# A change to a kernel

A Trainium2 kernel in raw Bass. Each change is traced through the code before it is run; then its result is given, and at the end why.

## The inputs

From the reference program:

~~~python
kernel_name = 'mk_rec_standalone_d1_rec_r8_3a41ec'
~~~

The reference program's inputs, by name, type and shape:

~~~text
r_x: float32 [512, 32, 128]
r_noise: float32 [512, 32, 8]
L0_rec_ln1_w: float32 [128]
L0_rec_ln1_b: float32 [128]
L0_rec_ln2_w: float32 [128]
L0_rec_ln2_b: float32 [128]
L0_rec_Wq: float32 [4, 128, 32]
L0_rec_Wk: float32 [4, 128, 32]
L0_rec_Wv: float32 [4, 128, 32]
L0_rec_Wo: float32 [128, 128]
L0_rec_bo: float32 [128]
L0_rec_Wr: float32 [128, 8]
L0_rec_br: float32 [8]
L0_rec_Wn: float32 [128, 8]
L0_rec_bn: float32 [8]
L0_rec_Wsk: float32 [128, 1]
L0_rec_bsk: float32 [1]
L0_rec_W1: float32 [8, 128, 512]
L0_rec_b1: float32 [8, 512]
L0_rec_W2: float32 [8, 512, 128]
L0_rec_b2: float32 [8, 128]
~~~

## The kernel

This version passes the check below. Parts that the changes do not touch are left out, as marked.

~~~python
from contextlib import ExitStack
import concourse.bass as bass
from concourse import mybir
ALU = mybir.AluOpType
ACT = mybir.ActivationFunctionType
AX = mybir.AxisListType
F32 = mybir.dt.float32
F32R = mybir.dt.float32r
BF16 = mybir.dt.bfloat16
U32 = mybir.dt.uint32
P = 128
EPS = 1e-5
NEG = -1e30
def wait(eng, sem, value):
    if not (isinstance(value, int) and value <= 0):
        eng.wait_ge(sem, value)
def build(nc, x, noise, ln1_w, ln1_b, ln2_w, ln2_b, Wq, Wk, Wv, Wo, bo, Wr, br, Wn, bn, Wsk, bsk,
          W1, b1, W2, b2, out):
    B, T, C = x.shape
    H, _, HS = Wq.shape
    E, _, HF = W1.shape
    K = 2
    N = B * T
    J = 4
    G = J * P
    NG = N // G
    NB = P // T
    CH = HF // P
    MG = K * N // G + E
    ER = N + G
    RW = 132
    LW = 96
    NL = 2 * E + 1
    FAR = 1 << 24
    BLANKS = 5
    SCALE = float(C) ** -0.5
    assert C == P and HS == 32 and T == 32 and H * HS == C and NG % 4 == 0 and MG % 4 == 0
    xt = x.rearrange("b t c -> (b t) c").rearrange("(n p) c -> p n c", p=P)
    noise_t = noise.rearrange("b t e -> (b t) e").rearrange("(n p) e -> p n e", p=P)
    out_t = out.rearrange("b t c -> (b t) c").rearrange("(n p) c -> p n c", p=P)
    rows = nc.dram_tensor("expert_rows", [E * ER + BLANKS * G, RW], F32, kind="Internal").ap()
    results = nc.dram_tensor("expert_results", [K * N, C], F32, kind="Internal").ap()
    results_t = results.rearrange("(k n p) c -> p k n c", k=K, p=P)
    wsplit1 = nc.dram_tensor("split_weights1", [E * P, 2 * HF + CH], F32, kind="Internal").ap()
    wsplit2 = nc.dram_tensor("split_weights2", [E * P, 2 * HF + 1], F32, kind="Internal").ap()
    ctx = ExitStack()
    with ctx:
        def sb(name, shape, dt=F32):
            return ctx.enter_context(nc.sbuf_tensor(name, shape, dt))
        def sem(name):
            return ctx.enter_context(nc.semaphore(name))
        ident = sb("ident", [P, P])
        before = sb("before", [P, P], BF16)
        ones = sb("ones", [P, P], BF16)
        zeros = sb("zeros", [P, P])
        filler = sb("filler", [P, 2 * P], BF16)
        causal = sb("causal", [P, T])
        in_batch = sb("in_batch", [P, NB, T])
# ... lines 59 to 68 left out
        one = sb("one", [P, 1])
        xres = sb("xres", [P, N // P, C])
        noise_sb = sb("noise_sb", [P, N // P, E])
        gates = sb("gates", [P, N // P, K])
        keep = sb("keep", [P, N // P])
        gdiff = sb("gdiff", [P, N // P])
        gexp = sb("gexp", [P, N // P])
        gden = sb("gden", [P, N // P])
        gfirst = sb("gfirst", [P, N // P])
        gsecond = sb("gsecond", [P, N // P])
        fill = sb("fill", [P, E])
        stats = sb("stats", [P, 2, J, 6])
        moments = sb("moments", [P, 2, J, 2])
# ... lines 82 to 88 left out
        z1 = sb("z1", [P, 2, J, C])
        z2 = sb("z2", [P, 2, J, C])
# ... lines 91 to 111 left out
        top = sb("top", [P, J, 8])
# ... lines 113 to 121 left out
        token = sb("token", [P, K, J])
        pay = sb("pay", [P, 2, K, J, RW])
# ... lines 124 to 128 left out
        ends = sb("ends", [P, E])
# ... lines 130 to 144 left out
        blank = sb("blank", [P, J, RW])
# ... lines 146 to 155 left out
        hhi = sb("hhi", [P, CH, G], F32R)
        hlo = sb("hlo", [P, CH, G], F32R)
        yT = sb("yT", [C, G])
        yin = [hhi[:, 0:K], hhi[:, K:2 * K], hlo[:, 0:K], hlo[:, K:2 * K]]
        yin = [y.rearrange("p k (j c) -> p k j c", c=C).bitcast(F32) for y in yin]
        half = z1
        fin = z2
        xg = [pay[:, i // 2, i % 2] for i in range(4)]
        yrow = [(z1, z2)[i // 2][:, i % 2] for i in range(4)]
        ps = ctx.enter_context(nc.psum_tensor("ps", [P, 8, 512], F32))
# ... lines 166 to 182 left out
        s_blank_word = sem("blank_word")
        s_blank_out = sem("blank_out")
        s_pay_zeroed = sem("pay_zeroed")
# ... lines 186 to 210 left out
        s_x1_made = sem("x1_made")
# ... lines 212 to 215 left out
        s_route = sem("route")
# ... lines 217 to 224 left out
        s_table = sem("table")
        s_fill_u = sem("fill_u")
        s_gate_exp = sem("gate_exp")
        s_gate = sem("gate")
        s_pads_out = sem("pads_out")
        s_zeros_set = sem("zeros_set")
        s_results_zeroed = sem("results_zeroed")
        s_e_in0 = sem("e_in0")
        s_e_in1 = sem("e_in1")
        s_e_in2 = sem("e_in2")
# ... lines 235 to 243 left out
        s_words_kept = sem("words_kept")
# ... lines 245 to 255 left out
        s_yrow_copied = sem("yrow_copied")
        s_res_out0 = sem("res_out0")
        s_res_out1 = sem("res_out1")
        s_res_out2 = sem("res_out2")
        s_res_out3 = sem("res_out3")
        s_f_in0 = sem("f_in0")
        s_f_in1 = sem("f_in1")
        s_f_in2 = sem("f_in2")
        s_f_in3 = sem("f_in3")
        s_f_half = sem("f_half")
        s_f_made = sem("f_made")
        s_f_out0 = sem("f_out0")
        s_f_out1 = sem("f_out1")
        x_in, sent = [s_x_in0, s_x_in1], [s_sent0, s_sent1]
        w1_in, w2_in = [s_w1_in0, s_w1_in1, s_w1_in2, s_w1_in3], [s_w2_in0, s_w2_in1, s_w2_in2, s_w2_in3]
        e_in = [s_e_in0, s_e_in1, s_e_in2, s_e_in3]
        res_out = [s_res_out0, s_res_out1, s_res_out2, s_res_out3]
        f_in, f_out = [s_f_in0, s_f_in1, s_f_in2, s_f_in3], [s_f_out0, s_f_out1]
        Y_BANKS = (4, 7)
        NORM = 7
        ROUTE = 18
        SENT = 16 * K * J
        CONSTS = 16 * 11
        TABLE = 16
        pay_u = pay[:].bitcast(U32)
        blank_u = blank[:].bitcast(U32)
        def pair(n, par, per):
            if isinstance(n, int):
                return (n // 2) * per
            return n * (per // 2) - par * (per // 2)
        def quad(n, slot, per):
            if isinstance(n, int):
                return (n // 4) * per
            return n * (per // 4) - slot * (per // 4)
        def blocks(eng, body):
            eng.wait_ge(s_table, TABLE)
            used = eng.value_load(blocks_more[0:1, 0:1], min_val=0, max_val=MG - 4) + 4
            for i in range(4):
                body(i, i)
            with eng.Fori(4, MG - 3, 4) as i:
                with eng.If(i < used):
                    for d in range(4):
                        body(i + d, d)
            return used
        def tiles(a, n):
            return a[:, bass.ds(n * J, J), :]
        def tile(a, n, j):
            return a[:, bass.ds(n * J + j, 1), :]
        def pipeline(eng, step):
            for t in range(-2, 5):
                step(t, t % 2)
            with eng.Fori(5, NG - 4, 2) as t:
                step(t, 1)
                step(t + 1, 0)
            for t in range(NG - 3, NG + 3):
                step(t, t % 2)
        def apart(eng, *waits):
            known = [(q, v if isinstance(v, int) else eng.to_reg(v)) for q, v in waits]
            if not all(isinstance(v, int) for _, v in known):
                eng.wait_ge(s_pool_consts, 1)
            for q, v in known:
                wait(eng, q, v)
        def live(n):
            return not isinstance(n, int) or 0 <= n < NG
        def splits(t):
            at = {**{e - 2: e for e in range(4)}, **{NG - 7 + e: e for e in range(4, E)}}
            return at.get(t) if isinstance(t, int) else None
        def has(i):
            return not isinstance(i, int) or i >= 0
        def upto(n):
            return min(n, NG) if isinstance(n, int) else n
        block = ctx.enter_context(nc.Block())
        @block.sync
        def _(sp):
            def load_x(n, par):
                apart(sp, (s_z1, n - 1))
                sp.dma_start(tiles(xres, n), xt[:, bass.ds(n * J, J), :]).then_inc(x_in[par], 16)
            def zero_results(n):
                sp.dma_start(results[bass.ds(n * K * G, K * G), :].rearrange("(p r) c -> p r c", p=P),
                             zeros[:].unsqueeze(1).to_broadcast([P, K * J, C])).then_inc(s_results_zeroed, 16)
            load_x(0, 0)
            load_x(1, 1)
            sp.dma_start(norm1[:, 0:1], ln1_w.unsqueeze(1)).then_inc(s_consts_in, 16)
            sp.dma_start(norm1[:, 1:2], ln1_b.unsqueeze(1)).then_inc(s_consts_in, 16)
            sp.dma_start(norm2[:, 0:1], ln2_w.unsqueeze(1)).then_inc(s_consts_in, 16)
            sp.dma_start(norm2[:, 1:2], ln2_b.unsqueeze(1)).then_inc(s_consts_in, 16)
            sp.dma_start(wq[:], Wq.rearrange("h c s -> c h s")).then_inc(s_consts_in, 16)
            sp.dma_start(wk[:], Wk.rearrange("h c s -> c h s")).then_inc(s_consts_in, 16)
# ... lines 344 to 351 left out
            sp.dma_start(brouter[:, E:2 * E], bn.partition_broadcast(P)).then_inc(s_biases_in, 16)
            sp.dma_start(brouter[:, 2 * E:NL], bsk.partition_broadcast(P)).then_inc(s_biases_in, 16)
            sp.dma_start(noise_sb[:], noise_t).then_inc(s_noise_in, 16)
            sp.wait_ge(s_zeros_set, 1)
            with sp.Fori(2, NG - 1, 2) as n:
                load_x(n, 0)
                zero_results(n)
                load_x(n + 1, 1)
                zero_results(n + 1)
            zero_results(0)
            zero_results(1)
            with nc.allow_non_contiguous_dma(reason="a few KB of biases"):
                for e in range(E):
                    sp.dma_start(bias_t[:, e, 0:CH], b1[e].rearrange("(k p) -> p k", p=P)).then_inc(s_biases_in, 16)
                    sp.dma_start(bias_t[:, e, CH:CH + 1], b2[e].unsqueeze(1)).then_inc(s_biases_in, 16)
            sp.wait_ge(s_biases_in, 16 * (4 + 2 * E))
            with nc.allow_non_contiguous_dma(reason="a few KB of biases"):
                sp.dma_start(wsplit1.rearrange("(e p) w -> p e w", p=P)[:, :, 2 * HF:],
                             bias_t[:, :, 0:CH]).then_inc(s_bias_out, 16)
                sp.dma_start(wsplit2.rearrange("(e p) w -> p e w", p=P)[:, :, 2 * HF:],
                             bias_t[:, :, CH:CH + 1]).then_inc(s_bias_out, 16)
            sp.wait_ge(s_blank_word, 1)
            for e in range(BLANKS):
                sp.dma_start(rows[E * ER + e * G:E * ER + (e + 1) * G, :].rearrange("(p j) c -> p j c", j=J),
                             blank[:]).then_inc(s_blank_out, 16)
            sp.wait_ge(s_fill_u, 1)
            for e in range(E):
                first = sp.value_load(fill_u[0:1, e:e + 1], min_val=0, max_val=E * ER - G)
                sp.dma_start(rows[bass.ds(first, G), :].rearrange("(p j) c -> p j c", j=J),
                             blank[:]).then_inc(s_pads_out, 16)
            sp.wait_ge(s_blank_out, 16 * BLANKS)
            sp.wait_ge(s_pads_out, 16 * E)
# ... lines 384 to 386 left out
            for q in sent:
                sp.wait_ge(q, SENT * NG // 2)
            def load_block(i, slot):
                row = sp.value_load(rows_at[0:1, bass.ds(i, 1)], min_val=0, max_val=E * ER + (BLANKS - 1) * G)
                at = sp.value_load(weights_at[0:1, bass.ds(i, 1)], min_val=0, max_val=(E - 1) * P)
                apart(sp, (s_x32_made, i - 3),
                          (s_words_kept, i - 3))
                sp.dma_start(xg[slot], rows[bass.ds(row, G), :].rearrange("(p j) c -> p j c", j=J)
                             ).then_inc(e_in[slot], 16)
                apart(sp, (s_yT_made, i - 3))
                sp.dma_start(w1x[:, slot].bitcast(F32), wsplit1[bass.ds(at, P), :]).then_inc(w1_in[slot], 16)
                sp.dma_start(w2x[:, slot].bitcast(F32), wsplit2[bass.ds(at, P), :]).then_inc(w2_in[slot], 16)
            load_block(0, 0)
            used = blocks(sp, lambda i, slot: load_block(i + 1, (slot + 1) % 4))
            apart(sp, *[(q, used * (16 * J // 4)) for q in res_out])
            def load_results(n, slot):
                apart(sp, (s_f_made, n - 3))
                for k in range(K):
                    sp.dma_start(yin[slot][:, k], results_t[:, k, bass.ds(n * J, J), :]).then_inc(f_in[slot], 16)
            for n in range(4):
                load_results(n, n)
            with sp.Fori(4, NG - 3, 4) as n:
                for d in range(4):
                    load_results(n + d, d)
        @block.tensor
        def _(pe):
            def transposes(to, of, ready):
                for j in range(J):
                    m = nc.tensor.transpose(to[:, j * P:(j + 1) * P], of[:, j], ident[:])
                m.then_inc(ready, 1)
            def keep_clock(times):
                for _ in range(times):
                    nc.tensor.matmul(ps[:, 0, 2 * P:4 * P], ones[:], filler[:], start=True, stop=True)
# ... lines 420 to 505 left out
            def rows_in(i, slot):
                pe.wait_ge(e_in[slot], quad(i, slot, 16) + 16)
                wait(pe, s_x32_made, i)
                transposes(ps[:, 5, :], xg[slot][:, :, 0:C], s_xgT_made)
            def rows_out(i):
                wait(pe, s_yT_made, i + 1)
                wait(pe, s_yrow_copied, i)
                transposes(ps[:, 6, :], yT[:].rearrange("c (j p) -> c j p", j=J), s_yrow_made)
            def first_layer(i, slot, c):
                par = slot % 2
                w_hi = w1x[:, slot, c * P:(c + 1) * P]
                w_lo = w1x[:, slot, HF + c * P:HF + (c + 1) * P]
                if c == 0:
                    pe.wait_ge(s_x_lo, i + 1)
                    pe.wait_ge(w1_in[slot], quad(i, slot, 16) + 16)
                wait(pe, s_h_hi, (i - 1) * CH + c + 1)
                nc.tensor.matmul(ps[:, c, :], w_hi, xhi[:, par], start=True, stop=False)
                nc.tensor.matmul(ps[:, c, :], w_hi, xlo[:, par], start=False, stop=False)
                nc.tensor.matmul(ps[:, c, :], w_lo, xhi[:, par], start=False, stop=True).then_inc(s_h_made, 1)
            def second_layer(i, slot, c):
                w_hi = w2x[:, slot, c * P:(c + 1) * P]
                w_lo = w2x[:, slot, HF + c * P:HF + (c + 1) * P]
                if c == 0:
                    pe.wait_ge(w2_in[slot], quad(i, slot, 16) + 16)
                    wait(pe, s_yT_made, i - 1)
                pe.wait_ge(s_h_lo, i * CH + c + 1)
                bank = Y_BANKS[slot % 2]
                nc.tensor.matmul(ps[:, bank, :], w_hi, hhi[:, c], start=(c == 0), stop=False)
                nc.tensor.matmul(ps[:, bank, :], w_lo, hhi[:, c], start=False, stop=False)
                nc.tensor.matmul(ps[:, bank, :], w_hi, hlo[:, c], start=False, stop=(c == CH - 1)).then_inc(s_y_part, 1)
            def experts(i, slot):
                for c in range(CH):
                    if has(i - 1):
                        second_layer(i - 1, (slot - 1) % 4, c)
                    first_layer(i, slot, c)
                    if c == 0 and has(i - 2):
                        rows_out(i - 2)
                    if c == 1:
                        rows_in(i + 1, (slot + 1) % 4)
# ... lines 545 to 555 left out
        def _(act):
            raw = wraw[:].rearrange("p (w f) -> p w f", w=2)
            def load_raw(e):
                act.dma_start(wraw[:, 0:HF], W1[e]).then_inc(s_raw_in, 16)
                act.dma_start(wraw[:, HF:2 * HF].rearrange("p (k c) -> p k c", c=C),
                              W2[e].rearrange("(k p) c -> p k c", p=P)).then_inc(s_raw_in, 16)
            def norm_rows(z, which, n):
                for j in range(J):
                    m = nc.scalar.activation(z[:, j:j + 1], tile(xres, n, j), ACT.Identity,
                                             bias=shift[:, which, j:j + 1], scale=rstd[:, which, j:j + 1])
                return m
            def step(t, par):
# ... lines 568 to 634 left out
                if live(n):
                    wait(act, sent[par], pair(n, par, SENT))
                    nc.scalar.activation(pay[:, par, :, :, 0:C], z2[:, par].unsqueeze(1).to_broadcast([P, K, J, C]),
                                         ACT.Copy).then_inc(s_pay_made, 1)
# ... lines 639 to 645 left out
            act.wait_ge(s_consts_in, CONSTS)
            act.wait_ge(s_pool_consts, 1)
            pipeline(nc.scalar, step)
            act.wait_ge(s_route, NG * ROUTE)
            nc.scalar.activation(gexp[:], gdiff[:], ACT.Exp).then_inc(s_gate_exp, 1)
            def affine_rows(i):
                act.wait_ge(s_xgT_made, i + 1)
                wait(act, s_x_lo, i)
                nc.scalar.activation(x32[:], ps[:, 5, :], ACT.Identity, bias=norm2[:, 1:2],
                                     scale=norm2[:, 0:1]).then_inc(s_x32_made, 1)
            def experts(i, slot):
                for c in range(CH):
                    act.wait_ge(s_h_made, i * CH + c + 1)
                    wait(act, s_h_lo, i * CH + c - 1)
                    b1_c = w1x[:, slot, 2 * HF + c:2 * HF + c + 1].bitcast(F32)
                    nc.scalar.activation(h32[:, c % 2], ps[:, c, :], ACT.Relu, bias=b1_c).then_inc(s_h32_made, 1)
                    wait(act, s_y_part, (i - 1) * CH + c + 1)
                    nc.scalar.activation(hhi[:, c], ps[:, c, :], ACT.Relu, bias=b1_c).then_inc(s_h_hi, 1)
                    if c == 1:
                        affine_rows(i + 1)
            affine_rows(0)
            blocks(nc.scalar, experts)
            def store(n, par):
                act.wait_ge(s_f_made, n + 1)
                act.dma_start(out_t[:, bass.ds(n * J, J), :], fin[:, par]).then_inc(f_out[par], 16)
            with nc.scalar.Fori(0, NG - 1, 2) as n:
                store(n, 0)
                store(n + 1, 1)
            for q in f_out:
                act.wait_ge(q, 16 * NG // 2)
        @block.vector
        def _(dve):
            ev = nc.vector
            def step(t, par):
# ... lines 680 to 684 left out
                if live(n):
                    dve.wait_ge(s_wo_made, n + 1)
                    dve.wait_ge(s_bo_added, n + 1)
                    ev.tensor_tensor(tiles(xres, n), ps[:, 4, :].rearrange("p (j c) -> p j c", j=J), tiles(xres, n),
                                     ALU.add).then_inc(s_x1_made, 1)
                if norms:
                    if live(t + 2):
# ... lines 692 to 745 left out
                if live(n):
                    zn = logit[:, :, E:2 * E]
                    dve.wait_ge(s_noise_log, n + 1)
                    if isinstance(n, int) and n == 0:
                        dve.wait_ge(s_noise_in, 16)
                    ev.scalar_tensor_tensor(spl[:], zn, 0.0, nlog[:], ALU.max, ALU.add).then_inc(s_route, 1)
                    dve.wait_ge(s_route, n * ROUTE + 4)
                    ev.tensor_tensor(nsp[:], spl[:], tiles(noise_sb, n), ALU.mult).then_inc(s_route, 1)
                    dve.wait_ge(s_route, n * ROUTE + 5)
                    ev.tensor_tensor(noisy[:], nsp[:], logit[:, :, 0:E], ALU.add).then_inc(s_route, 1)
                    apart(dve, (s_route, n * ROUTE + 6))
                    for j in range(J):
# ... lines 758 to 760 left out
                    for j in range(J):
                        m = ev.max_index(top_i[:, j], top[:, j], noisy[:, j])
                    m.then_inc(s_route, 1)
                    ev.tensor_tensor(gdiff[:, bass.ds(n * J, J)], top[:, :, 1], top[:, :, 0],
                                     ALU.subtract).then_inc(s_route, 1)
                    dve.wait_ge(s_route, n * ROUTE + 8)
                    ev.scalar_tensor_tensor(top_f[:], top_i[:, :, 0:K].rearrange("p j k -> p k j"), 1.0,
                                            keep[:, bass.ds(n * J, J)].unsqueeze(1).to_broadcast([P, K, J]),
                                            ALU.add, ALU.mult).then_inc(s_route, 1)
                    dve.wait_ge(s_route, n * ROUTE + 10)
                    ev.tensor_tensor(hot[:].rearrange("p k j e -> p (k j) e"),
                                     top_f[:].rearrange("p k j -> p (k j)").unsqueeze(2).to_broadcast([P, K * J, E]),
                                     expert_no[:].unsqueeze(1).to_broadcast([P, K * J, E]),
                                     ALU.is_equal).then_inc(s_route, 1)
                    dve.wait_ge(s_route, n * ROUTE + 11)
                    wait(dve, s_rank_made, n)
                    ev.tensor_tensor(hot_any[:], hot[:, 0], hot[:, 1], ALU.add).then_inc(s_route, 1)
                    ev.tensor_scalar(far[:], keep[:, bass.ds(n * J, J)], -float(FAR), float(FAR), ALU.mult,
                                     ALU.add).then_inc(s_route, 1)
                n = t
                if live(n):
# ... lines 782 to 787 left out
                if live(n):
# ... lines 789 to 800 left out
                    ev.tensor_tensor(rows_of[:, odd].rearrange("p (k j) -> p k j", k=K),
                                     row_sum[:].rearrange("p (k j) -> p k j", k=K),
                                     far[:].unsqueeze(1).to_broadcast([P, K, J]), ALU.add).then_inc(s_route, 1)
                n = t
                if live(n):
# ... lines 806 to 810 left out
                if e is not None:
                    dve.wait_ge(s_cut_high, e + 1)
                    ev.tensor_tensor(wcut[:, :, HF:2 * HF], wraw[:].rearrange("p (w f) -> p w f", w=2),
                                     wcut[:, :, 0:HF].bitcast(F32), ALU.subtract).then_inc(s_cut_low, 1)
            dve.wait_ge(s_pool_consts, 1)
            ev.tensor_reduce(causal[:], in_batch[:].rearrange("p b u -> p u b"), AX.X, ALU.add).then_inc(s_causal_made, 1)
            dve.wait_ge(s_causal_made, 1)
            dve.wait_ge(s_biases_in, 16 * 4)
            pipeline(nc.vector, step)
            dve.wait_ge(s_route, NG * ROUTE)
            ev.tensor_copy(fill_u[:], fill[:]).then_inc(s_fill_u, 1)
            ev.tensor_tensor(count[:], fill[:], region_no[:], ALU.subtract).then_inc(s_table, 1)
            dve.wait_ge(s_table, 1)
            ev.tensor_tensor(over[:], count[:].unsqueeze(2).to_broadcast([P, E, NG]),
                             steps512[:].unsqueeze(1).to_broadcast([P, E, NG]), ALU.is_gt).then_inc(s_table, 1)
            dve.wait_ge(s_table, 2)
            ev.tensor_reduce(blocks_of[:], over[:], AX.X, ALU.add).then_inc(s_table, 1)
            dve.wait_ge(s_table, 3)
            ev.tensor_tensor(ends3[:], below[:], blocks_of[:].unsqueeze(1).to_broadcast([P, E, E]),
                             ALU.mult).then_inc(s_table, 1)
            dve.wait_ge(s_table, 4)
            ev.tensor_reduce(ends[:], ends3[:], AX.X, ALU.add).then_inc(s_table, 1)
            ev.tensor_scalar(jump[:], blocks_of[:], float(-G), float(ER), ALU.mult, ALU.add).then_inc(s_table, 1)
            dve.wait_ge(s_table, 6)
# ... lines 835 to 840 left out
            dve.wait_ge(s_table, 9)
            ev.tensor_reduce(row_part[:], past_jump[:], AX.X, ALU.add).then_inc(s_table, 1)
            ev.tensor_scalar(weights_at[:], exp_f[:], float(E - 1), float(P), ALU.min, ALU.mult).then_inc(s_table, 1)
            dve.wait_ge(s_table, 11)
            ev.scalar_tensor_tensor(rows_at[:], block_no[:], float(G), row_part[:], ALU.mult,
                                    ALU.add).then_inc(s_table, 1)
            ev.tensor_tensor(fours_used[:], fours[:], ends[:, E - 1:E].to_broadcast([P, MG // 4]),
                             ALU.is_lt).then_inc(s_table, 1)
            dve.wait_ge(s_table, 13)
            ev.tensor_reduce(fours_sum[:], fours_used[:], AX.X, ALU.add).then_inc(s_table, 1)
            dve.wait_ge(s_table, 14)
            ev.tensor_scalar(fours_sum[:], fours_sum[:], 1.0, 4.0, ALU.max, ALU.mult).then_inc(s_table, 1)
            dve.wait_ge(s_table, 15)
            ev.tensor_scalar(blocks_more[:], fours_sum[:], -4.0, None, ALU.add).then_inc(s_table, 1)
            dve.wait_ge(s_gate_exp, 1)
            ev.tensor_scalar(gden[:], gexp[:], 1.0, None, ALU.add).then_inc(s_gate, 1)
            dve.wait_ge(s_gate, 1)
            ev.reciprocal(gfirst[:], gden[:]).then_inc(s_gate, 1)
            dve.wait_ge(s_gate, 2)
            ev.tensor_tensor(gates[:, :, 0], gfirst[:], keep[:], ALU.mult).then_inc(s_gate, 1)
            ev.tensor_tensor(gsecond[:], gexp[:], gfirst[:], ALU.mult).then_inc(s_gate, 1)
            dve.wait_ge(s_gate, 4)
            ev.tensor_tensor(gates[:, :, 1], gsecond[:], keep[:], ALU.mult).then_inc(s_gate, 1)
            dve.wait_ge(s_gate, 5)
            def split_rows(i, par):
                dve.wait_ge(s_x32_made, i + 1)
                wait(dve, s_h_made, (i - 1) * CH)
                ev.tensor_copy(xhi[:, par], x32[:]).then_inc(s_x_hi, 1)
                dve.wait_ge(s_x_hi, i + 1)
                ev.tensor_tensor(xlo[:, par], x32[:], xhi[:, par].bitcast(F32), ALU.subtract).then_inc(s_x_lo, 1)
            def copy_yT(i, slot):
                dve.wait_ge(s_y_part, (i + 1) * CH)
                wait(dve, s_yrow_made, i)
                ev.tensor_scalar(yT[:], ps[:, Y_BANKS[slot % 2], :], w2x[:, slot, 2 * HF:2 * HF + 1].bitcast(F32), None,
                                 ALU.add).then_inc(s_yT_made, 1)
            def copy_rows(i, slot):
                dve.wait_ge(s_yrow_made, i + 1)
                wait(dve, res_out[slot], quad(i, slot, 16 * J))
                ev.tensor_copy(yrow[slot].rearrange("p j c -> p (j c)"), ps[:, 6, :]).then_inc(s_yrow_copied, 1)
            def keep_words(i, slot):
                dve.wait_ge(e_in[slot], quad(i, slot, 16) + 16)
                wait(dve, res_out[slot], quad(i, slot, 16 * J))
                ev.tensor_copy(words[:, slot], xg[slot][:, :, C].bitcast(U32)).then_inc(s_words_kept, 1)
            def experts(i, slot):
                par = slot % 2
                for c in range(CH):
                    if c == 3 and has(i - 1):
                        copy_yT(i - 1, (slot - 1) % 4)
                    dve.wait_ge(s_h_hi, i * CH + c + 1)
                    wait(dve, s_y_part, (i - 1) * CH + c + 1)
                    ev.tensor_tensor(hlo[:, c], h32[:, c % 2], hhi[:, c].bitcast(F32), ALU.subtract).then_inc(s_h_lo, 1)
                    if c == 0 and has(i - 2):
                        copy_rows(i - 2, (slot - 2) % 4)
                    if c == 1:
                        split_rows(i + 1, 1 - par)
                keep_words(i + 1, (slot + 1) % 4)
            split_rows(0, 0)
            keep_words(0, 0)
            used = blocks(nc.vector, experts)
            copy_rows(used - 2, 2)
            copy_yT(used - 1, 3)
            copy_rows(used - 1, 3)
            def combine(n, slot):
                par = slot % 2
                dve.wait_ge(f_in[slot], quad(n, slot, 16 * K) + 16 * K)
                for j in range(J):
                    m = ev.scalar_tensor_tensor(half[:, par, j:j + 1], yin[slot][:, 0, j:j + 1],
                                                tile(gates, n, j)[:, 0, 0:1], tile(xres, n, j), ALU.mult, ALU.add)
                m.then_inc(s_f_half, 1)
                dve.wait_ge(s_f_half, n + 1)
                wait(dve, f_out[par], pair(n, par, 16))
                for j in range(J):
                    m = ev.scalar_tensor_tensor(fin[:, par, j:j + 1], yin[slot][:, 1, j:j + 1],
                                                tile(gates, n, j)[:, 0, 1:2], half[:, par, j:j + 1], ALU.mult, ALU.add)
                m.then_inc(s_f_made, 1)
            for n in range(4):
                combine(n, n)
            with nc.vector.Fori(4, NG - 3, 4) as n:
                for d in range(4):
                    combine(n + d, d)
        @block.gpsimd
        def _(pool):
            g = nc.gpsimd
# ... lines 924 to 928 left out
            g.memset(ones[:], 1.0)
            g.memset(one[:], 1.0)
            g.memset(filler[:], 1.0)
            g.memset(zeros[:], 0.0).then_inc(s_zeros_set, 1)
            g.iota(expert_no[:], [[1, E]], base=1, channel_multiplier=0, allow_small_or_imprecise_dtypes=True)
            g.iota(fill[:], [[ER, E]], base=0, channel_multiplier=0, allow_small_or_imprecise_dtypes=True)
            g.iota(region_no[:], [[ER, E]], base=0, channel_multiplier=0, allow_small_or_imprecise_dtypes=True)
            g.iota(steps512[:], [[G, NG]], base=0, channel_multiplier=0, allow_small_or_imprecise_dtypes=True)
            g.iota(fours[:], [[4, MG // 4]], base=0, channel_multiplier=0, allow_small_or_imprecise_dtypes=True)
            g.iota(block_no[:], [[1, MG + 1]], base=0, channel_multiplier=0, allow_small_or_imprecise_dtypes=True)
            pool.wait_ge(s_ident_set, 1)
            g.affine_select(ident[:], ident[:], pattern=[[-1, P]], compare_op=ALU.not_equal, fill=1.0, base=0,
                            channel_multiplier=1)
            pool.wait_ge(s_mask_set, 3)
            g.affine_select(in_batch[:], in_batch[:], pattern=[[-T, NB], [-1, T]], compare_op=ALU.is_ge, fill=NEG,
                            base=0, channel_multiplier=1).then_inc(s_batch_mask, 1)
            pool.wait_ge(s_batch_mask, 1)
            g.affine_select(in_batch[:], in_batch[:], pattern=[[-T, NB], [0, T]], compare_op=ALU.is_ge, fill=0.0,
                            base=0, channel_multiplier=1)
            g.affine_select(before[:], before[:], pattern=[[1, P]], compare_op=ALU.is_gt, fill=0.0, base=0,
                            channel_multiplier=-1)
            g.affine_select(below[:], below[:], pattern=[[1, E], [-1, E]], compare_op=ALU.is_ge, fill=0.0, base=0,
                            channel_multiplier=0).then_inc(s_pool_consts, 1)
            g.iota(token[:], [[N, K], [P, J]], base=0, channel_multiplier=1,
                   allow_small_or_imprecise_dtypes=True).then_inc(s_token_next, 1)
            g.memset(pay[:], 0.0).then_inc(s_pay_zeroed, 1)
            g.memset(blank[:], 0.0).then_inc(s_blank_set, 1)
            pool.wait_ge(s_blank_set, 1)
            g.iota(blank_u[:, :, C:C + 1], [[0, J]], base=FAR, channel_multiplier=0).then_inc(s_blank_word, 1)
            def step(t, par):
                odd = 1 - par
                n = t + 2
                if live(n):
                    apart(pool, (s_z1, n + 1))
                    g.tensor_tensor(tiles(xres, n), tiles(xres, n), bo_row[:].unsqueeze(1).to_broadcast([P, J, C]),
                                    ALU.add).then_inc(s_bo_added, 1)
                n = t
                if live(n):
                    apart(pool, (s_p_inv, n + 1),
                                (s_pT_made, n))
                    g.tensor_tensor(pn[:], probs[:], prec[:].unsqueeze(3).to_broadcast([P, H, J, T]),
                                    ALU.mult).then_inc(s_p_norm, 1)
                n = t - 3
                if live(n):
                    apart(pool, (sent[odd], pair(n, odd, SENT)),
                                (s_token_next, n + 1))
                    g.tensor_copy(pay_u[:, odd, :, :, C], token[:]).then_inc(s_word_made, 1)
                    apart(pool, (s_word_made, n + 1))
                    g.tensor_scalar(token[:], token[:], float(G), None, ALU.add).then_inc(s_token_next, 1)
                    apart(pool, (s_route, n * ROUTE + 18),
                                (s_pay_made, n + 1))
                    for k in range(K):
                        for j in range(J):
                            g.indirect_dma_start(rows, bass.IndirectOffsetOnAxis(
                                ap=rows_of[:, odd, k * J + j:k * J + j + 1], axis=0),
                                pay[:, odd, k, j, :], None, bounds_check=E * ER - 1,
                                oob_is_err=False).then_inc(sent[odd], 16)
            pool.wait_ge(s_pay_zeroed, 1)
            pool.wait_ge(s_biases_in, 16 * 4)
            pipeline(nc.gpsimd, step)
            def scatter(i, slot):
                apart(pool, (s_yrow_copied, i + 1))
                for j in range(J):
                    g.indirect_dma_start(results, bass.IndirectOffsetOnAxis(
                        ap=words[:, slot, j:j + 1], axis=0),
                        yrow[slot][:, j, :], None, bounds_check=K * N - 1,
                        oob_is_err=False).then_inc(res_out[slot], 16)
            def experts(i, slot):
                if has(i - 2):
                    scatter(i - 2, (slot - 2) % 4)
            pool.wait_ge(s_results_zeroed, 16 * NG)
            used = blocks(nc.gpsimd, experts)
            scatter(used - 2, 2)
            scatter(used - 1, 3)
_INS = ['r_x', 'r_noise', 'L0_rec_ln1_w', 'L0_rec_ln1_b', 'L0_rec_ln2_w', 'L0_rec_ln2_b', 'L0_rec_Wq', 'L0_rec_Wk',
        'L0_rec_Wv', 'L0_rec_Wo', 'L0_rec_bo', 'L0_rec_Wr', 'L0_rec_br', 'L0_rec_Wn', 'L0_rec_bn', 'L0_rec_Wsk',
        'L0_rec_bsk', 'L0_rec_W1', 'L0_rec_b1', 'L0_rec_W2', 'L0_rec_b2']
def kernel(**inputs):
# ... lines 1007 to 1012 left out
    for name in _INS:
        a = _np.ascontiguousarray(inputs[name])
        arrays[f"in_{name}"] = a
        args.append(nc.dram_tensor(f"in_{name}", a.shape, _mybir.dt.from_np(a.dtype), kind="ExternalInput").ap())
    out = nc.dram_tensor("out_0", inputs['r_x'].shape, _mybir.dt.float32, kind="ExternalOutput").ap()
    build(nc, *args, out)
    r = _run(nc, [arrays], core_ids=[0])
    return r.results[0]["out_0"]
~~~

## The check

Each version is built for the chip and then run in the instruction-level simulator with its race detector on. The run must end, and the outputs must be finite and agree with the reference within bounds. A version can fail by a data race, a semaphore race, a deadlock, NaN or inf, wrong values, a read of memory that it has not written, or a refusal by the build. The simulator fills memory that was never written with NaN and refuses most reads of bytes that still belong to an earlier tile. The race detector takes semaphore waits and drains, with what follows from them, as order. Queue order serves between TensorE's matmuls and transposes, except in the row-tile case below; on another engine it does not order a compute instruction's write after an earlier compute instruction's read, whatever the distance. It also counts as data races, when nothing orders them, two engines on one PSUM bank and 32-partition quadrant, reads included; two matmuls from different row tiles of one tiling mode into one bank and quadrant; and two Pool instructions in which different Q7 cores both read or both write the same 16 partitions, the cores being counted from each operand's start partition. A wait on an engine's compute instruction covers its earlier compute instructions. Most reads of SBUF or PSUM bytes last written under another tensor's name are refused, padding included.

## Change 1, to the kernel above

~~~diff
--- before.py
+++ after.py
@@ -33,14 +33,13 @@
     NL = 2 * E + 1
     FAR = 1 << 24
     BLANKS = 5
+    BEHIND = 4
     SCALE = float(C) ** -0.5
     assert C == P and HS == 32 and T == 32 and H * HS == C and NG % 4 == 0 and MG % 4 == 0
     xt = x.rearrange("b t c -> (b t) c").rearrange("(n p) c -> p n c", p=P)
     noise_t = noise.rearrange("b t e -> (b t) e").rearrange("(n p) e -> p n e", p=P)
-    out_t = out.rearrange("b t c -> (b t) c").rearrange("(n p) c -> p n c", p=P)
+    out_t = out[0:N, :].rearrange("(n p) c -> p n c", p=P)
     rows = nc.dram_tensor("expert_rows", [E * ER + BLANKS * G, RW], F32, kind="Internal").ap()
-    results = nc.dram_tensor("expert_results", [K * N, C], F32, kind="Internal").ap()
-    results_t = results.rearrange("(k n p) c -> p k n c", k=K, p=P)
     wsplit1 = nc.dram_tensor("split_weights1", [E * P, 2 * HF + CH], F32, kind="Internal").ap()
     wsplit2 = nc.dram_tensor("split_weights2", [E * P, 2 * HF + 1], F32, kind="Internal").ap()
     ctx = ExitStack()
@@ -52,7 +51,6 @@
         ident = sb("ident", [P, P])
         before = sb("before", [P, P], BF16)
         ones = sb("ones", [P, P], BF16)
-        zeros = sb("zeros", [P, P])
         filler = sb("filler", [P, 2 * P], BF16)
         causal = sb("causal", [P, T])
         in_batch = sb("in_batch", [P, NB, T])
@@ -69,13 +67,7 @@
         one = sb("one", [P, 1])
         xres = sb("xres", [P, N // P, C])
         noise_sb = sb("noise_sb", [P, N // P, E])
-        gates = sb("gates", [P, N // P, K])
         keep = sb("keep", [P, N // P])
-        gdiff = sb("gdiff", [P, N // P])
-        gexp = sb("gexp", [P, N // P])
-        gden = sb("gden", [P, N // P])
-        gfirst = sb("gfirst", [P, N // P])
-        gsecond = sb("gsecond", [P, N // P])
         fill = sb("fill", [P, E])
         stats = sb("stats", [P, 2, J, 6])
         moments = sb("moments", [P, 2, J, 2])
@@ -156,10 +148,10 @@
         hhi = sb("hhi", [P, CH, G], F32R)
         hlo = sb("hlo", [P, CH, G], F32R)
         yT = sb("yT", [C, G])
-        yin = [hhi[:, 0:K], hhi[:, K:2 * K], hlo[:, 0:K], hlo[:, K:2 * K]]
-        yin = [y.rearrange("p k (j c) -> p k j c", c=C).bitcast(F32) for y in yin]
-        half = z1
-        fin = z2
+        gate_e = sb("gate_e", [P, 4, J, 2])
+        gate_d = sb("gate_d", [P, J])
+        gate_r = sb("gate_r", [P, J])
+        gate = sb("gate", [P, 4, J])
         xg = [pay[:, i // 2, i % 2] for i in range(4)]
         yrow = [(z1, z2)[i // 2][:, i % 2] for i in range(4)]
         ps = ctx.enter_context(nc.psum_tensor("ps", [P, 8, 512], F32))
@@ -225,10 +217,11 @@
         s_table = sem("table")
         s_fill_u = sem("fill_u")
         s_gate_exp = sem("gate_exp")
+        s_gate_den = sem("gate_den")
+        s_gate_inv = sem("gate_inv")
         s_gate = sem("gate")
         s_pads_out = sem("pads_out")
-        s_zeros_set = sem("zeros_set")
-        s_results_zeroed = sem("results_zeroed")
+        s_x1_out = sem("x1_out")
         s_e_in0 = sem("e_in0")
         s_e_in1 = sem("e_in1")
         s_e_in2 = sem("e_in2")
@@ -258,19 +251,10 @@
         s_res_out1 = sem("res_out1")
         s_res_out2 = sem("res_out2")
         s_res_out3 = sem("res_out3")
-        s_f_in0 = sem("f_in0")
-        s_f_in1 = sem("f_in1")
-        s_f_in2 = sem("f_in2")
-        s_f_in3 = sem("f_in3")
-        s_f_half = sem("f_half")
-        s_f_made = sem("f_made")
-        s_f_out0 = sem("f_out0")
-        s_f_out1 = sem("f_out1")
         x_in, sent = [s_x_in0, s_x_in1], [s_sent0, s_sent1]
         w1_in, w2_in = [s_w1_in0, s_w1_in1, s_w1_in2, s_w1_in3], [s_w2_in0, s_w2_in1, s_w2_in2, s_w2_in3]
         e_in = [s_e_in0, s_e_in1, s_e_in2, s_e_in3]
         res_out = [s_res_out0, s_res_out1, s_res_out2, s_res_out3]
-        f_in, f_out = [s_f_in0, s_f_in1, s_f_in2, s_f_in3], [s_f_out0, s_f_out1]
         Y_BANKS = (4, 7)
         NORM = 7
         ROUTE = 18
@@ -330,9 +314,9 @@
             def load_x(n, par):
                 apart(sp, (s_z1, n - 1))
                 sp.dma_start(tiles(xres, n), xt[:, bass.ds(n * J, J), :]).then_inc(x_in[par], 16)
-            def zero_results(n):
-                sp.dma_start(results[bass.ds(n * K * G, K * G), :].rearrange("(p r) c -> p r c", p=P),
-                             zeros[:].unsqueeze(1).to_broadcast([P, K * J, C])).then_inc(s_results_zeroed, 16)
+            def store_x1(n):
+                sp.wait_ge(s_x1_made, n + 1)
+                sp.dma_start(out_t[:, bass.ds(n * J, J), :], tiles(xres, n)).then_inc(s_x1_out, 16)
             load_x(0, 0)
             load_x(1, 1)
             sp.dma_start(norm1[:, 0:1], ln1_w.unsqueeze(1)).then_inc(s_consts_in, 16)
@@ -352,14 +336,13 @@
             sp.dma_start(brouter[:, E:2 * E], bn.partition_broadcast(P)).then_inc(s_biases_in, 16)
             sp.dma_start(brouter[:, 2 * E:NL], bsk.partition_broadcast(P)).then_inc(s_biases_in, 16)
             sp.dma_start(noise_sb[:], noise_t).then_inc(s_noise_in, 16)
-            sp.wait_ge(s_zeros_set, 1)
-            with sp.Fori(2, NG - 1, 2) as n:
+            for n in range(2, BEHIND + 2):
+                load_x(n, n % 2)
+            with sp.Fori(BEHIND + 2, NG - 1, 2) as n:
                 load_x(n, 0)
-                zero_results(n)
+                store_x1(n - BEHIND - 2)
                 load_x(n + 1, 1)
-                zero_results(n + 1)
-            zero_results(0)
-            zero_results(1)
+                store_x1(n - BEHIND - 1)
             with nc.allow_non_contiguous_dma(reason="a few KB of biases"):
                 for e in range(E):
                     sp.dma_start(bias_t[:, e, 0:CH], b1[e].rearrange("(k p) -> p k", p=P)).then_inc(s_biases_in, 16)
@@ -374,6 +357,10 @@
             for e in range(BLANKS):
                 sp.dma_start(rows[E * ER + e * G:E * ER + (e + 1) * G, :].rearrange("(p j) c -> p j c", j=J),
                              blank[:]).then_inc(s_blank_out, 16)
+            sp.dma_start(out[N:N + G, :].rearrange("(p j) c -> p j c", j=J),
+                         blank[:, :, 0:C]).then_inc(s_x1_out, 16)
+            for n in range(NG - BEHIND - 2, NG):
+                store_x1(n)
             sp.wait_ge(s_fill_u, 1)
             for e in range(E):
                 first = sp.value_load(fill_u[0:1, e:e + 1], min_val=0, max_val=E * ER - G)
@@ -390,7 +377,8 @@
                 row = sp.value_load(rows_at[0:1, bass.ds(i, 1)], min_val=0, max_val=E * ER + (BLANKS - 1) * G)
                 at = sp.value_load(weights_at[0:1, bass.ds(i, 1)], min_val=0, max_val=(E - 1) * P)
                 apart(sp, (s_x32_made, i - 3),
-                          (s_words_kept, i - 3))
+                          (s_words_kept, i - 3),
+                          (s_gate_exp, i - 3))
                 sp.dma_start(xg[slot], rows[bass.ds(row, G), :].rearrange("(p j) c -> p j c", j=J)
                              ).then_inc(e_in[slot], 16)
                 apart(sp, (s_yT_made, i - 3))
@@ -399,15 +387,6 @@
             load_block(0, 0)
             used = blocks(sp, lambda i, slot: load_block(i + 1, (slot + 1) % 4))
             apart(sp, *[(q, used * (16 * J // 4)) for q in res_out])
-            def load_results(n, slot):
-                apart(sp, (s_f_made, n - 3))
-                for k in range(K):
-                    sp.dma_start(yin[slot][:, k], results_t[:, k, bass.ds(n * J, J), :]).then_inc(f_in[slot], 16)
-            for n in range(4):
-                load_results(n, n)
-            with sp.Fori(4, NG - 3, 4) as n:
-                for d in range(4):
-                    load_results(n + d, d)
         @block.tensor
         def _(pe):
             def transposes(to, of, ready):
@@ -646,8 +625,10 @@
             act.wait_ge(s_consts_in, CONSTS)
             act.wait_ge(s_pool_consts, 1)
             pipeline(nc.scalar, step)
-            act.wait_ge(s_route, NG * ROUTE)
-            nc.scalar.activation(gexp[:], gdiff[:], ACT.Exp).then_inc(s_gate_exp, 1)
+            def gate_rows(i, slot):
+                act.wait_ge(e_in[slot], quad(i, slot, 16) + 16)
+                wait(act, s_gate, i - 3)
+                nc.scalar.activation(gate_e[:, slot], xg[slot][:, :, C + 1:C + 3], ACT.Exp).then_inc(s_gate_exp, 1)
             def affine_rows(i):
                 act.wait_ge(s_xgT_made, i + 1)
                 wait(act, s_x_lo, i)
@@ -663,16 +644,11 @@
                     nc.scalar.activation(hhi[:, c], ps[:, c, :], ACT.Relu, bias=b1_c).then_inc(s_h_hi, 1)
                     if c == 1:
                         affine_rows(i + 1)
+                    if c == 2:
+                        gate_rows(i + 1, (slot + 1) % 4)
             affine_rows(0)
+            gate_rows(0, 0)
             blocks(nc.scalar, experts)
-            def store(n, par):
-                act.wait_ge(s_f_made, n + 1)
-                act.dma_start(out_t[:, bass.ds(n * J, J), :], fin[:, par]).then_inc(f_out[par], 16)
-            with nc.scalar.Fori(0, NG - 1, 2) as n:
-                store(n, 0)
-                store(n + 1, 1)
-            for q in f_out:
-                act.wait_ge(q, 16 * NG // 2)
         @block.vector
         def _(dve):
             ev = nc.vector
@@ -761,8 +737,11 @@
                     for j in range(J):
                         m = ev.max_index(top_i[:, j], top[:, j], noisy[:, j])
                     m.then_inc(s_route, 1)
-                    ev.tensor_tensor(gdiff[:, bass.ds(n * J, J)], top[:, :, 1], top[:, :, 0],
-                                     ALU.subtract).then_inc(s_route, 1)
+                    wait(dve, sent[odd], pair(n, odd, SENT))
+                    second = top[:, :, 1].unsqueeze(1).to_broadcast([P, K, J])
+                    first = top[:, :, 0].unsqueeze(1).to_broadcast([P, K, J])
+                    ev.tensor_tensor(pay[:, odd, 1, :, C + 2], top[:, :, 1], top[:, :, 0], ALU.subtract)
+                    ev.tensor_tensor(pay[:, odd, :, :, C + 1], second, first, ALU.subtract).then_inc(s_route, 1)
                     dve.wait_ge(s_route, n * ROUTE + 8)
                     ev.scalar_tensor_tensor(top_f[:], top_i[:, :, 0:K].rearrange("p j k -> p k j"), 1.0,
                                             keep[:, bass.ds(n * J, J)].unsqueeze(1).to_broadcast([P, K, J]),
@@ -815,6 +794,7 @@
             dve.wait_ge(s_pool_consts, 1)
             ev.tensor_reduce(causal[:], in_batch[:].rearrange("p b u -> p u b"), AX.X, ALU.add).then_inc(s_causal_made, 1)
             dve.wait_ge(s_causal_made, 1)
+            dve.wait_ge(s_pay_zeroed, 1)
             dve.wait_ge(s_biases_in, 16 * 4)
             pipeline(nc.vector, step)
             dve.wait_ge(s_route, NG * ROUTE)
@@ -852,16 +832,6 @@
             ev.tensor_scalar(fours_sum[:], fours_sum[:], 1.0, 4.0, ALU.max, ALU.mult).then_inc(s_table, 1)
             dve.wait_ge(s_table, 15)
             ev.tensor_scalar(blocks_more[:], fours_sum[:], -4.0, None, ALU.add).then_inc(s_table, 1)
-            dve.wait_ge(s_gate_exp, 1)
-            ev.tensor_scalar(gden[:], gexp[:], 1.0, None, ALU.add).then_inc(s_gate, 1)
-            dve.wait_ge(s_gate, 1)
-            ev.reciprocal(gfirst[:], gden[:]).then_inc(s_gate, 1)
-            dve.wait_ge(s_gate, 2)
-            ev.tensor_tensor(gates[:, :, 0], gfirst[:], keep[:], ALU.mult).then_inc(s_gate, 1)
-            ev.tensor_tensor(gsecond[:], gexp[:], gfirst[:], ALU.mult).then_inc(s_gate, 1)
-            dve.wait_ge(s_gate, 4)
-            ev.tensor_tensor(gates[:, :, 1], gsecond[:], keep[:], ALU.mult).then_inc(s_gate, 1)
-            dve.wait_ge(s_gate, 5)
             def split_rows(i, par):
                 dve.wait_ge(s_x32_made, i + 1)
                 wait(dve, s_h_made, (i - 1) * CH)
@@ -876,11 +846,21 @@
             def copy_rows(i, slot):
                 dve.wait_ge(s_yrow_made, i + 1)
                 wait(dve, res_out[slot], quad(i, slot, 16 * J))
-                ev.tensor_copy(yrow[slot].rearrange("p j c -> p (j c)"), ps[:, 6, :]).then_inc(s_yrow_copied, 1)
+                dve.wait_ge(s_gate, i + 1)
+                ev.tensor_tensor(yrow[slot], ps[:, 6, :].rearrange("p (j c) -> p j c", c=C),
+                                 gate[:, slot].unsqueeze(2).to_broadcast([P, J, C]),
+                                 ALU.mult).then_inc(s_yrow_copied, 1)
             def keep_words(i, slot):
                 dve.wait_ge(e_in[slot], quad(i, slot, 16) + 16)
                 wait(dve, res_out[slot], quad(i, slot, 16 * J))
                 ev.tensor_copy(words[:, slot], xg[slot][:, :, C].bitcast(U32)).then_inc(s_words_kept, 1)
+            def make_gates(i, slot):
+                dve.wait_ge(s_gate_exp, i + 1)
+                ev.tensor_scalar(gate_d[:], gate_e[:, slot, :, 0], 1.0, None, ALU.add).then_inc(s_gate_den, 1)
+                dve.wait_ge(s_gate_den, i + 1)
+                ev.reciprocal(gate_r[:], gate_d[:]).then_inc(s_gate_inv, 1)
+                dve.wait_ge(s_gate_inv, i + 1)
+                ev.tensor_tensor(gate[:, slot], gate_r[:], gate_e[:, slot, :, 1], ALU.mult).then_inc(s_gate, 1)
             def experts(i, slot):
                 par = slot % 2
                 for c in range(CH):
@@ -894,30 +874,14 @@
                     if c == 1:
                         split_rows(i + 1, 1 - par)
                 keep_words(i + 1, (slot + 1) % 4)
+                make_gates(i + 1, (slot + 1) % 4)
             split_rows(0, 0)
             keep_words(0, 0)
+            make_gates(0, 0)
             used = blocks(nc.vector, experts)
             copy_rows(used - 2, 2)
             copy_yT(used - 1, 3)
             copy_rows(used - 1, 3)
-            def combine(n, slot):
-                par = slot % 2
-                dve.wait_ge(f_in[slot], quad(n, slot, 16 * K) + 16 * K)
-                for j in range(J):
-                    m = ev.scalar_tensor_tensor(half[:, par, j:j + 1], yin[slot][:, 0, j:j + 1],
-                                                tile(gates, n, j)[:, 0, 0:1], tile(xres, n, j), ALU.mult, ALU.add)
-                m.then_inc(s_f_half, 1)
-                dve.wait_ge(s_f_half, n + 1)
-                wait(dve, f_out[par], pair(n, par, 16))
-                for j in range(J):
-                    m = ev.scalar_tensor_tensor(fin[:, par, j:j + 1], yin[slot][:, 1, j:j + 1],
-                                                tile(gates, n, j)[:, 0, 1:2], half[:, par, j:j + 1], ALU.mult, ALU.add)
-                m.then_inc(s_f_made, 1)
-            for n in range(4):
-                combine(n, n)
-            with nc.vector.Fori(4, NG - 3, 4) as n:
-                for d in range(4):
-                    combine(n + d, d)
         @block.gpsimd
         def _(pool):
             g = nc.gpsimd
@@ -929,7 +893,6 @@
             g.memset(ones[:], 1.0)
             g.memset(one[:], 1.0)
             g.memset(filler[:], 1.0)
-            g.memset(zeros[:], 0.0).then_inc(s_zeros_set, 1)
             g.iota(expert_no[:], [[1, E]], base=1, channel_multiplier=0, allow_small_or_imprecise_dtypes=True)
             g.iota(fill[:], [[ER, E]], base=0, channel_multiplier=0, allow_small_or_imprecise_dtypes=True)
             g.iota(region_no[:], [[ER, E]], base=0, channel_multiplier=0, allow_small_or_imprecise_dtypes=True)
@@ -949,12 +912,12 @@
                             channel_multiplier=-1)
             g.affine_select(below[:], below[:], pattern=[[1, E], [-1, E]], compare_op=ALU.is_ge, fill=0.0, base=0,
                             channel_multiplier=0).then_inc(s_pool_consts, 1)
-            g.iota(token[:], [[N, K], [P, J]], base=0, channel_multiplier=1,
+            g.iota(token[:], [[0, K], [P, J]], base=0, channel_multiplier=1,
                    allow_small_or_imprecise_dtypes=True).then_inc(s_token_next, 1)
             g.memset(pay[:], 0.0).then_inc(s_pay_zeroed, 1)
             g.memset(blank[:], 0.0).then_inc(s_blank_set, 1)
             pool.wait_ge(s_blank_set, 1)
-            g.iota(blank_u[:, :, C:C + 1], [[0, J]], base=FAR, channel_multiplier=0).then_inc(s_blank_word, 1)
+            g.iota(blank_u[:, :, C:C + 1], [[1, J]], base=N, channel_multiplier=J).then_inc(s_blank_word, 1)
             def step(t, par):
                 odd = 1 - par
                 n = t + 2
@@ -988,15 +951,17 @@
             pipeline(nc.gpsimd, step)
             def scatter(i, slot):
                 apart(pool, (s_yrow_copied, i + 1))
+                if has(i - 1):
+                    apart(pool, (res_out[(slot - 1) % 4], quad(i - 1, (slot - 1) % 4, 16 * J) + 16 * J))
                 for j in range(J):
-                    g.indirect_dma_start(results, bass.IndirectOffsetOnAxis(
+                    g.indirect_dma_start(out, bass.IndirectOffsetOnAxis(
                         ap=words[:, slot, j:j + 1], axis=0),
-                        yrow[slot][:, j, :], None, bounds_check=K * N - 1,
-                        oob_is_err=False).then_inc(res_out[slot], 16)
+                        yrow[slot][:, j, :], None, bounds_check=N + G - 1,
+                        compute_op=ALU.add).then_inc(res_out[slot], 16)
             def experts(i, slot):
                 if has(i - 2):
                     scatter(i - 2, (slot - 2) % 4)
-            pool.wait_ge(s_results_zeroed, 16 * NG)
+            pool.wait_ge(s_x1_out, 16 * (NG + 1))
             used = blocks(nc.gpsimd, experts)
             scatter(used - 2, 2)
             scatter(used - 1, 3)
@@ -1014,7 +979,9 @@
         a = _np.ascontiguousarray(inputs[name])
         arrays[f"in_{name}"] = a
         args.append(nc.dram_tensor(f"in_{name}", a.shape, _mybir.dt.from_np(a.dtype), kind="ExternalInput").ap())
-    out = nc.dram_tensor("out_0", inputs['r_x'].shape, _mybir.dt.float32, kind="ExternalOutput").ap()
+    shape = inputs['r_x'].shape
+    rows = shape[0] * shape[1]
+    out = nc.dram_tensor("out_0", (rows + 512, shape[2]), _mybir.dt.float32, kind="ExternalOutput").ap()
     build(nc, *args, out)
     r = _run(nc, [arrays], core_ids=[0])
-    return r.results[0]["out_0"]
+    return r.results[0]["out_0"][:rows].reshape(shape)
~~~

### Trace

1. The diff in order.
 - Constants: `BEHIND = 4`; `out_t` cut from a 2-D `out` of N+G rows; `results` dropped.
 - SBUF: `zeros`, `gates`, `gdiff` and others, `yin`, `half`, `fin` go; `gate_e`, `gate_d`, `gate_r`, `gate` come.
 - Semaphores: `gate_den`, `gate_inv`, `x1_out` come; `f_*`, `zeros_set`, `results_zeroed` go.
 - SP: zero stores become `store_x1`; trash rows are zeroed; `load_block` gains `s_gate_exp`; result loads go.
 - ACT: one `Exp` becomes `gate_rows` per block; stores go.
 - DVE: pay columns C+1 and C+2 are written; `copy_rows` multiplies; `make_gates` comes; `combine` goes.
 - Pool: token and blank words change; scatter adds into `out`, one block after another.
 - Host: output with 512 extra rows, sliced on return.

2. Do `store_x1` calls cover 0..NG-1 once? Four unrolled loads give n=2..5. `Fori(BEHIND + 2, NG - 1, 2)` runs n=6, 8, ..., NG-2. Trip 6 stores 0 and 1, trip 8 stores 2 and 3, and the last stores NG-8 and NG-7. `range(NG - BEHIND - 2, NG)` stores NG-6..NG-1. With the trash DMA that is NG+1 increments of 16, and Pool waits `16 * (NG + 1)`, the full total. Overlapping DMAs on this semaphore do no harm, since only the total is awaited.

3. Can SP block itself? At n=6, `load_x(6)` needs s_z1 of 5, then `store_x1(0)` needs x1 of block 0. Six loads are already issued, and the next pair needs x1 only of blocks six behind. The pipeline spans t+2 to t-3, so x1 of n-6 does not need load n+1 within that depth. `xres` has a separate region per tile; the old `combine` read it as the residual, so it is final after `s_x1_made`, and the store waits on exactly that.

4. Can the 64-wait on `s_biases_in` now be met by later bias DMAs? Those are issued after the SP loop, which requires x1 blocks; x1 needs DVE past its 64-wait and `s_bo_added` from Pool past its own. Removed `s_zeros_set` did not carry that order. Closed.

5. Pay columns. DVE writes `pay[:, odd, 1, :, C + 2]` and `pay[:, odd, :, :, C + 1]`. The memset is ordered by the added `s_pay_zeroed` wait. Reads by batch n-2's DMAs are ordered by `wait(dve, sent[odd], pair(n, odd, SENT))`: n=0,1 need nothing, n=2 needs 128, n=7 needs 384. Batch n cannot post early, because Pool first needs `n * ROUTE + 18`. ACT writes 0:C and Pool column C, so bytes are disjoint. Only the second instruction increments, but waiting on it covers the first. The count stays 18, as one increment replaced one.

6. Is `top` finished before those reads? The `max` and its wait are in left-out lines 758–760; nothing changed there, and the next `max` follows an s_route wait later than these reads.

7. Could the new DVE wait deadlock? Pool sends n-2 at its step n+1, after needing `s_p_inv` for n+1. The stage index of the route section is left out. Parity gives t-1 or t-3; Pool consumes it at t-3, and the pipeline's tail runs to NG+2, which suits t-3. Then DVE at step n+3 awaits a Pool step two earlier, and no cycle appears. The printed lines show no cycle, though the index itself is unseen.

8. Gate values. With d = second − first, column C+1 is d for both k; C+2 is 0 for k=0 from the memset and d for k=1. `gate_d` is 1+exp(d), so the gates are 1/(1+e^d) and e^d/(1+e^d). Dropped `keep` factors: a token with keep 0 gets `far` = 2^24, beyond the row bounds, and is never scattered, so it contributes nothing. Blank rows give 0.5, finite.

9. `gate_rows` waits e_in: block 0 at 16, block 5 (slot 1) at 32. The buffer is freed by `s_gate, i - 3`. Reload of xg[slot] for block 4 waits `s_gate_exp` of 1. The trip used-1 asks for block `used`, which SP loads, since its body loads i+1. Order around the loop: ACT reaches c=2 of block i needing s_h_lo of i*CH+1, which DVE gives before its `make_gates(i+1)`. No cycle. The removed ACT `s_route` wait is replaced by e_in and `s_xgT_made`.

10. DVE hazards in `make_gates`. Rewriting `gate_d` follows the earlier wait on `s_gate_inv`. Rewriting `gate_r` comes after `s_gate_den, i + 1`, whose instruction is later than the previous gate product, so the wait covers that read. Rewriting `gate[:, slot]` for block 4 occurs in experts(3), after copy_rows(0) in experts(2), covered by the `s_gate_inv` wait. `copy_rows(i)` waits `s_gate, i + 1`. Its product has one PSUM input and one SBUF broadcast, within the PSUM page's limit of one PSUM tensor input in the Trainium skill.

11. Destination indices. Token is n*512 + j*128 + p for both k, matching out_t's `(n p)`. Blank word is N + 4p + j, up to N+511, equal to `bounds_check=N + G - 1`. Default out-of-bounds handling therefore meets no bad index.

12. Does one scatter add a row twice? The DMA page of the Trainium skill says duplicate indices in one accumulate lose additions, and another accumulate in flight on the same bytes does too. A block holds one expert, where a token occurs once. Pads are a contiguous run of blank rows, up to 511, read as consecutive rows, so their words differ. Thus the four unordered j DMAs touch different rows. Across blocks, tokens and trash words repeat; `scatter(i)` waits `quad(i - 1, ...) + 16 * J`: block 1 waits 64 on slot 0, block 5 waits 128 on slot 0, the last waits used*16 on slot 2. Closed for every pair.

13. Is `out` initialised before the adds? The x1 stores and trash zeroing are all awaited through `s_x1_out`; `blank` is ready by SP's `s_blank_word` wait. Accumulation is issued from Pool, the queue that supports it. SP finally waits all res_out totals. The host returns the first N rows reshaped.

14. Remaining: `yrow` reuse still waits res_out, and words likewise. A tensor and a semaphore both named "gate" are different kinds of object; no printed line shows a clash.

15. The riskiest access is the repeated accumulate into `out`, closed by the added wait on block i-1's res_out. The remaining doubt is the unseen stage index in step 7. The forecast is that the version passes.

Verdict before the run: it passes the check (chance of passing: 77 in 100).

### Result

The version failed with a semaphore race.

~~~text
SemaphoreRace: The program ends on core 0 but no engine of the core is ordered after these semaphore increments. Wait for each on core 0 before the program ends (a plain Pool drain also waits for Pool's own DMAs):
  semaphore $171 w1_in0: SP (I-686) (incremented it to 144)
  semaphore $175 w2_in0: SP (I-691) (incremented it to 144)
~~~

## Trying a fix

The message names the last increments of `w1_in0` and `w2_in0`, both to 144, nine loads of 16. SP's `blocks` body calls `load_block(i + 1, ...)`, so blocks 0 to `used` are loaded and slot 0 gets `used // 4 + 1` loads; 144 gives `used` 32. PE waits in `first_layer` and `second_layer` only for blocks below `used`, so at most 128 on slot 0. Before the change, result loads followed on SP's queue and DVE awaited `f_in`, which likely gave the order. Deleting `load_results` set the fault off. A repair must await `used * 4 + 16` on both semaphores; SP, which issues the loads and holds `used`, can do so at its end. The extra `e_in0` load is already awaited by `rows_in`, `gate_rows` and `keep_words`; slots 1 to 3 have no extra load.

~~~diff
--- before.py
+++ after.py
@@ -388,4 +388,5 @@
             used = blocks(sp, lambda i, slot: load_block(i + 1, (slot + 1) % 4))
             apart(sp, *[(q, used * (16 * J // 4)) for q in res_out])
+            apart(sp, *[(q, used * (16 // 4) + 16) for q in (w1_in[0], w2_in[0])])
         @block.tensor
         def _(pe):
~~~

With `used` 32 the new waits ask for 32 * 4 + 16 = 144, exactly the totals in the message, so SP ends after both increments. Both loads are issued before the waits and need only `s_yT_made` of an earlier block, so no deadlock arises. SP takes two more register values, as other `apart` calls do. The remaining risk is a fault in the output values that the end-of-program report hid; the message lists no further semaphore. Chance of passing: 90 in 100.

The patched version passed the check.

The run confirms that two waits on SP suffice; the patched version was not run on a chip. The patch cures the fault and gives up no part of the change. "A repair must await" is too strong: the surplus weight loads could be left out instead. That PE awaits the weights only for blocks below `used` rests in part on its left-out call of `experts`; the message agrees with it. "Need only `s_yT_made`" is false: `load_block` first waits for `s_x32_made`, `s_words_kept` and `s_gate_exp`. The order by the old result loads is only inferred.

## Why change 1 failed

The deciding rule comes from the message: before the program ends, some engine must be ordered after each DMA's increment. What protected the surplus weight loads before the change was likely the DMA order: by the Trainium skill's DMA page, a semaphore write lands only after every earlier write from its SDMA engine, and these 128-partition loads use all 16 engines. The unused weights cannot spoil this output; whether a late increment would hurt a following run on a chip is not settled.

The trace in hindsight. Step 9 met the place and stopped short: "The trip used-1 asks for block `used`, which SP loads, since its body loads i+1." It checked only that `e_in` would arrive, and did not ask who awaits the two weight semaphores that the same `load_block` raises.

Step 1 listed that "result loads go", but no later step examined which order left with `load_results` and `combine`. Step 13 noted that "SP finally waits all res_out totals", but those totals come from Pool's queue and say nothing of SP's last two weight loads. Step 15 named only the unseen stage index as remaining doubt, which was too narrow, and its forecast of a pass was wrong. The pass of the patched version shows that the stage index doubted in step 7 caused no failure in this check.

To carry over. When a change removes a phase that follows a loop of DMAs, list every semaphore that the last DMAs raise, surplus prefetches included. For each, find an engine that is still ordered after its final increment before the program ends, by a wait on that semaphore, by order that follows from another wait or, for Pool's own DMAs, by a plain Pool drain.
